# A change to a kernel

A Trainium2 kernel in raw Bass. Each change is traced through the code before it is run; then its result is given, and at the end why.

## The inputs

From the reference program:

~~~python
kernel_name = 'mk_vit_tower_d2_tok_img256_r4_5aeefe'
~~~

The reference program's inputs, by name, type and shape:

~~~text
x: float32 [128, 1, 84, 84]
L0_tok_weight: float32 [1600, 64]
L0_tok_bias: float32 [64]
L0_attn_Wq: float32 [64, 64]
L0_attn_Wk: float32 [64, 64]
L0_attn_Wv: float32 [64, 64]
L0_ffn_hl_w: float32 [4, 16, 64]
L0_ffn_hl_b: float32 [4, 16]
L0_ffn_wq: float32 [4, 4, 16, 16]
L0_ffn_wk: float32 [4, 16, 16]
L0_ffn_wv: float32 [4, 16, 16]
L0_ffn_gate_w: float32 [4, 4, 64]
L0_ffn_gate_b: float32 [4, 4]
L0_ffn_ln_g: float32 [16]
L0_ffn_ln_b: float32 [16]
L0_ffn_fc1_w: float32 [16, 16]
L0_ffn_fc1_b: float32 [16]
L0_ffn_fc2_w: float32 [16, 16]
L0_ffn_fc2_b: float32 [16]
L0_ffn_fnorm_g: float32 [16]
L0_ffn_fnorm_b: float32 [16]
L0_ffn_fgate_w: float32 [4, 64]
L1_attn_Wq: float32 [64, 64]
L1_attn_bq: float32 [64]
L1_attn_Wk: float32 [64, 64]
L1_attn_bk: float32 [64]
L1_attn_Wv: float32 [64, 64]
L1_attn_bv: float32 [64]
L1_attn_Wo: float32 [64, 64]
L1_attn_bo: float32 [64]
L1_ffn_W1: float32 [64, 256]
L1_ffn_b1: float32 [256]
L1_ffn_Wg: float32 [256, 8]
L1_ffn_bg: float32 [8]
L1_ffn_Wd: float32 [8, 256, 64]
L1_ffn_bd: float32 [8, 64]
~~~

## The kernel

This version passes the check below. Parts that the changes do not touch are left out, as marked.

~~~python
import concourse.bass as bass
from concourse import mybir
from contextlib import ExitStack
B, S, D = 128, 5, 64
PH, PW, SW = 64, 25, 12
PAIRS = (SW * (S - 1) + PW + 1) // 2
STEPS = SW // 2
NH, DH, NE = 4, 16, 4
NC = NE * NH
HID, E = 256, 8
KC = HID // 128
EPS, EPS_FFN = 1e-5, 1e-8
S0 = 3
S1 = S - S0
WARM_GATES = 42
WN = E * D + E
VW = 2 * D + NH
FW = VW + NE * NC
HALF = E // 2 * D
WA_N = E + HALF
ACT_TOKENS, DVE_TOKENS = (0, 2), (1, 3)
XCHUNKS = [(7, 9), (9, 12), (12, 18), (18, 24), (24, 30), (30, PAIRS), (0, 4), (4, 7)]
W_LAST = 2 * 2 * D
W_AT = [W_LAST + D, 0, 2 * D] + [W_LAST + D + 2 * D * (j - 2) for j in range(3, STEPS)]
WSPLIT = W_LAST
def table(*entries):
    at, found = 0, {}
    for name, count in entries:
        found[name] = (at, count)
        at += count
    return found, at
TOKB, N_TOKB = table(("tok_b", S * D), ("ones", 128))
WA, N_WA = table(("q", D), ("k", D), ("v", D), ("centre", D))
WB, N_WB = table(("hl_t", D + 1), ("hl", D), ("centre", D), ("mean", NH), ("bd_vt", D), ("bd_g", NE * NC), ("bd_q", NE * D),
                 ("bd_k", D), ("fc1", D), ("fc2", D), ("ln_g", 1), ("ln_b", 1), ("fn_g", 1), ("fn_b", 1),
                 ("fg_block", NH * NH), ("fg_t", NH))
WC, N_WC = table(("q", D), ("k", D), ("bk", 1), ("bq", 1), ("v", D), ("bv", 1), ("o_t", D), ("bo", D),
                 ("ones", 128), ("w1", HID))
ROWS, N_ROWS = table(("gate_b", NC), ("bg", E), ("first", E), ("ln_g", D), ("ln_b", D),
                     ("fn_g", D), ("fn_b", D))
def vit_tower_kernel(nc: bass.Bass, x: bass.AP, w_tok: bass.AP, tokb: bass.AP, ident_in: bass.AP, wa: bass.AP,
# ... lines 42 to 44 left out
    ALU = mybir.AluOpType
    ACT = mybir.ActivationFunctionType
    X = mybir.AxisListType.X
    ctx = ExitStack()
    with ctx:
        def sb(name, shape, dt=fp32):
            return ctx.enter_context(nc.sbuf_tensor(name, shape, dt))
        def sem(name):
            return ctx.enter_context(nc.semaphore(name))
# ... lines 54 to 59 left out
        wc_sb = sb("wc_sb", [D + 1, N_WC])
        rows_sb = sb("rows_sb", [128, N_ROWS])
        onehot_sb = sb("onehot_sb", [NH, NH, 128])
        bd_sb = sb("bd_sb", [S * E, S * D])
        gate_rows_sb = sb("gate_rows_sb", [128, NE, NE * D])
        wd_sb = sb("wd_sb", [128, KC, WN])
        a0_t1 = sb("a0_t1", [D, D])
        a0_u = sb("a0_u", [D, D])
# ... lines 68 to 145 left out
        fg = sb("fg", [B, S, NH])
        fgm = sb("fgm", [B, S])
        fge = sb("fge", [B, S, NH])
        fgr = sb("fgr", [B, S])
        gT = sb("gT", [128, KC, S, B])
        mlm = sb("mlm", [B, S])
        ml = sb("ml", [B, S, E])
        me = sb("me", [B, S, E])
        mt2 = sb("mt2", [B, S, E])
        msel = sb("msel", [B, S, E])
        mcm = sb("mcm", [B, S])
        mr = sb("mr", [B, S])
        mt = sb("mt", [B, S, E])
        wsel = sb("wsel", [B, S, E])
        wselT = sb("wselT", [S * E, B])
        yprod = sb("yprod", [B, S, E + 1, D])
        fin = sb("fin", [B, S, D])
        c_eps = sb("c_eps", [128, 1])
        c_epsf = sb("c_epsf", [128, 1])
        psum = ctx.enter_context(nc.psum_tensor("psum", [128, 8, 512], fp32))
        bank = [psum[:, i, :] for i in range(8)]
        def part(tile, tab, name, n=None):
            a, c = tab[name]
            return tile[0:n, a:a + c] if n else tile[:, a:a + c]
        wt_in = [sem("wt_in0"), sem("wt_in1")]
        x_in = [sem(f"x_in{m}") for m in range(len(XCHUNKS))]
        tokb_in = sem("tokb_in")
        ident_in_s = sem("ident_in_s")
        wa_in = sem("wa_in")
        wb_in = sem("wb_in")
        wc_in = sem("wc_in")
# ... lines 177 to 226 left out
        g_ready = sem("g_ready")
        gate_b_ready = sem("gate_b_ready")
        iszero_ready = sem("iszero_ready")
        sxc_mm = sem("sxc_mm")
        sxc_ready = sem("sxc_ready")
        yc_ready = sem("yc_ready")
        f1_ready = sem("f1_ready")
        gained = sem("gained")
        fo_ready = sem("fo_ready")
        fc1_ready = sem("fc1_ready")
        hT_ready = sem("hT_ready")
        fc2_ready = sem("fc2_ready")
        fgl_mm = sem("fgl_mm")
        w1_ready = sem("w1_ready")
        gT_ready = sem("gT_ready")
        mlog_ready = sem("mlog_ready")
        y_dve = sem("y_dve")
        y_act = sem("y_act")
        y_last = sem("y_last")
        yprod_act = sem("yprod_act")
        wsel_ready = sem("wsel_ready")
        wsel_turned = sem("wsel_turned")
        wselT_ready = sem("wselT_ready")
        base_ready = sem("base_ready")
        base_in = sem("base_in")
        fin_ready = sem("fin_ready")
        out_done = [sem("out_done0"), sem("out_done1")]
        dve_step = sem("dve_step")
        act_step = sem("act_step")
        pool_step = sem("pool_step")
        fix_step = sem("fix_step")
        block = ctx.enter_context(nc.Block())
        def over(ap, n, at):
            shape = list(ap.shape)
            return ap.unsqueeze(at).broadcast_to(shape[:at] + [n] + shape[at:])
        LO, HI = slice(0, S0), slice(S0, S)
        def gate_products(engine, s):
            n = (s + 1) * NE
            return engine.tensor_tensor(gprod[s][:, 0:n, :].rearrange("b k (f h) -> b k f h", h=NH),
                                        gt[:, 0:s + 1, :].rearrange("b t (e f h) -> b (t e) f h", e=NE, h=NH),
                                        over(fp[:, s, 0:s + 1, :].rearrange("b t (e h) -> b (t e) h", h=NH), NE, 2),
                                        ALU.mult)
        def mixed_products(engine, t):
            return engine.tensor_tensor(mixp[:, t, t:S, :].rearrange("b s (n d) -> b s n d", n=NH),
                                        over(sxv[:, t, D:2 * D].rearrange("b (n d) -> b n d", n=NH), S - t, 1),
                                        over(pc[:, t:S, t, :], DH, 3), ALU.mult)
        @block.sync
        def _(sp):
            def load_x(m):
                a, b = XCHUNKS[m]
                sp.dma_start(x_sb[:, a:b, :], x[:, a:b, :]).then_inc(x_in[m], 16)
            sp.dma_start(wt_sb[:, 0:WSPLIT], w_tok[:, 0:WSPLIT]).then_inc(wt_in[0], 16)
            load_x(0)
            sp.dma_start(wt_sb[:, WSPLIT:], w_tok[:, WSPLIT:]).then_inc(wt_in[1], 16)
            load_x(1)
            load_x(2)
            sp.dma_start(wa_sb[:, :], wa).then_inc(wa_in, 16)
            for m in range(3, len(XCHUNKS)):
                load_x(m)
            sp.dma_start(ident[:, :], ident_in).then_inc(ident_in_s, 16)
            sp.dma_start(wb_sb[:, :], wb).then_inc(wb_in, 16)
            sp.dma_start(wc_sb[:, :], wc).then_inc(wc_in, 16)
            sp.dma_start(rows_sb[:, :], rows).then_inc(rows_in, 16)
            sp.dma_start(onehot_sb[:, :, :], onehot).then_inc(onehot_in, 16)
            sp.dma_start(gate_rows_sb[:, :, :], gate_rows).then_inc(gate_rows_in, 16)
            sp.dma_start(bd_sb[:, :], bd).then_inc(bd_in, 16)
            sp.dma_start(wd_sb[:, :, :], wd).then_inc(wd_in, 16)
            for i, (a, b) in enumerate(((0, S - 1), (S - 1, S))):
                sp.wait_ge(fin_ready, i + 1)
                sp.dma_start(out[:, a:b, :], fin[:, a:b, :]).then_inc(out_done[i], 16)
            for i in range(2):
                sp.wait_ge(out_done[i], 16)
        @block.gpsimd
        def _(pool):
            G = nc.gpsimd
            MUL = ALU.mult
            pool.dma_start(tokb_sb[:, :], tokb).then_inc(tokb_in, 16)
            def attention(k, src):
                pool.wait_ge(h_ready, 2 * k - 1)
                pool.wait_ge(q_hi_ready, k)
                for s in range(S1):
                    last = G.tensor_tensor(prod[:, S0 + s, :, :], over(q_hi[:, s, :], S, 1), src[:, :, :], MUL)
                last.then_inc(sprod_hi, 1)
                if k == 2:
                    G.tensor_tensor(hb[:, :, :], h[:, :, :], over(a1_c[:, 1:1 + D], S, 1), ALU.add).then_inc(hb_ready, 1)
                pool.wait_ge(v_ready, k)
                pool.wait_ge(p_ready, k)
                for s in range(S0, S):
                    last = G.tensor_tensor(pvp[:, s, :, :], v_sb[:, :, :], over(p[:, s, :], D, 2), MUL)
                last.then_inc(pvp_hi, 1)
            attention(1, h)
            pool.wait_ge(rows_in, 16)
            for s in range(S):
                last = G.tensor_copy(gprod[s][:, (s + 1) * NE, :], part(rows_sb, ROWS, "gate_b"))
            last.then_inc(gate_b_ready, 1)
            pool.wait_ge(sxv_act, 2)
            pool.wait_ge(sxv_dve, 1)
            for i, s in enumerate((4, 3)):
                n = s + 1
                pool.wait_ge(fq_ready, i + 1)
                G.tensor_tensor(fprod[s][:, :, :].rearrange("b t (e c) -> b t e c", e=NE),
                                over(fq_hi[:, s - S0, :].rearrange("b (e c) -> b e c", e=NE), n, 1),
                                over(sxv[:, 0:n, 0:D], NE, 2), MUL).then_inc(fprod_ready, 1)
            G.tensor_scalar(iszero[:, :, :], sxv[:, :, 0:D], 0.0, None, ALU.is_equal).then_inc(iszero_ready, 1)
            pool.wait_ge(g_ready, 1)
            pool.wait_ge(fp_ready, 1)
            gate_products(G, 4).then_inc(gprod_ready, 1)
            pool.wait_ge(pc_ready, 1)
            for t in (2, 3, 4):
                mixed_products(G, t).then_inc(mixp_pool, 1)
            pool.wait_ge(gained, 1)
            pool.wait_ge(rstd_ready, 4)
            G.tensor_tensor(xh[:, :, :], f1g[:, :, :].rearrange("b s (n d) -> b (s n) d", n=NH),
                            over(rs[:, :], DH, 2), MUL).then_inc(pool_step, 1)
            pool.wait_ge(pool_step, 1)
            G.tensor_tensor(fo[:, :, :], xh[:, :, :].rearrange("b (s n) d -> b s (n d)", n=NH),
                            over(part(rows_sb, ROWS, "fn_b"), S, 1), ALU.add).then_inc(fo_ready, 1)
            attention(2, h)
        @block.tensor
        def _(pe):
            def mm(o, lhsT, rhs, start=True, stop=True, **k):
                return nc.tensor.matmul(o, lhsT, rhs, start=start, stop=stop, **k)
            def keep_warm(n, spare=7):
                for _ in range(n):
                    mm(bank[spare][:, :], idle[:, :], idle[:, 0:1].broadcast_to([128, 512]))
            def turn(k, src, wait_lo, n_lo, wait_hi, n_hi, hi_first=False):
                for lo in ((False, True) if hi_first else (True, False)):
                    pe.wait_ge(*((wait_lo, n_lo) if lo else (wait_hi, n_hi)))
                    for s in range(S)[LO if lo else HI]:
                        o = bank[1][0:D, s * B:(s + 1) * B] if lo else bank[2][0:D, (s - S0) * B:(s - S0 + 1) * B]
                        last = nc.tensor.transpose(o, src[:, s, :], ident[:, :])
                    last.then_inc(turned_lo if lo else turned_hi, 1)
            def attention(k, w, extra):
                n = 2 * D + extra
                pe.wait_ge(aT_hi, [0, 1, 5][k])
                for s in range(S0, S):
                    last = mm(bank[4][:, (s - S0) * n:(s - S0 + 1) * n], aT[0:D, s, :], w[:, 0:n])
                last.then_inc(qv_hi_mm, 1)
                pe.wait_ge(aT_lo, [0, 1, 5][k])
                for s in range(S0):
                    last = mm(bank[3][:, s * n:(s + 1) * n], aT[0:D, s, :], w[:, 0:n])
                last.then_inc(qv_lo_mm, 1)
            def attended_hi(k, residual):
                hi = bank[2][:, 0:S1 * D]
                mm(hi, ident[:, :], residual[:, HI, :], stop=False)
                pe.wait_ge(pvp_hi, k)
                for t in range(S):
                    last = mm(hi, ident[:, :], pvp[:, HI, t, :], start=False, stop=(t == S - 1))
                last.then_inc(h_hi_mm, 1)
            pe.wait_ge(idle_ready, 1)
# ... lines 377 to 380 left out
            order = [q for a, b in XCHUNKS for q in range(a, b)]
            chunk = {a: m for m, (a, _) in enumerate(XCHUNKS)}
            for i, q in enumerate(order):
                m, j = divmod(q, STEPS)
                if q in chunk:
# ... lines 386 to 499 left out
            for rows, bk in ((LO, 5), (HI, 6)):
                mm(bank[bk][:, 0:(rows.stop - rows.start) * D], ident[:, :], f1[:, rows, :], stop=False,
                   skip_group_check=True)
            for i, (rows, bk) in enumerate(((LO, 5), (HI, 6))):
                pe.wait_ge(hT_ready, i + 1)
                for j, s in enumerate(range(S)[rows]):
                    last = mm(bank[bk][:, j * D:(j + 1) * D], hT[:, s, :], fc2, start=False, skip_group_check=True)
                last.then_inc(fc2_ready, 1)
            keep_warm(4)
# ... lines 509 to 526 left out
            pe.wait_ge(h_hi, 2)
            mm(bank[7][:, 0:S * D], ident[:, :], h[:, :, :], stop=False)
            keep_warm(9, spare=0)
            turn(6, xa, xa_lo, 3, xa_hi, 3)
            keep_warm(1, spare=0)
            w1 = WC["w1"][0]
            pe.wait_ge(aT_lo, 6)
            for c in range(KC):
                mm(bank[3 + c][:, 0:S0 * B], wc_sb[:, w1 + c * 128:w1 + (c + 1) * 128], aT[:, LO, :]).then_inc(w1_ready, 1)
            pe.wait_ge(aT_hi, 6)
            for c in range(KC):
                mm(bank[5 + c][:, 0:S1 * B], wc_sb[:, w1 + c * 128:w1 + (c + 1) * 128], aT[:, HI, :]).then_inc(w1_ready, 1)
            pe.wait_ge(wd_in, 16)
            def output(o, s, a, b, start=True):
                for c in range(KC):
                    last = mm(o, gT[:, c, s, :], wd_sb[:, c, a:b], start=(start and c == 0), stop=(c == KC - 1),
                              skip_group_check=not start)
                return last
            for s in range(S):
                if s in (0, S0):
                    pe.wait_ge(gT_ready, 2 if s == 0 else 4)
                last = output(bank[1 + s][:, 0:WA_N], s, 0, WA_N)
            last.then_inc(mlog_ready, 1)
            for i, s in enumerate(DVE_TOKENS):
                last = output(bank[6][:, i * HALF:(i + 1) * HALF], s, WA_N, WN)
            last.then_inc(y_dve, 1)
            pe.wait_ge(wsel_ready, 1)
            turned_w = bank[1 + ACT_TOKENS[-1]][0:S * E, WA_N:WA_N + B]
            nc.tensor.transpose(turned_w, wsel[:, :, :].rearrange("b s e -> b (s e)"), ident[:, :]).then_inc(wsel_turned, 1)
            output(bank[0][:, 0:HALF], ACT_TOKENS[0], WA_N, WN)
            pe.wait_ge(wselT_ready, 1)
            pe.wait_ge(bd_in, 16)
            mm(bank[7][:, 0:S * D], wselT[:, :], bd_sb[:, :], start=False).then_inc(base_ready, 1)
            output(bank[0][:, HALF:2 * HALF], ACT_TOKENS[1], WA_N, WN).then_inc(y_act, 1)
            output(bank[S][:, WA_N:WA_N + 3 * D], S - 1, WA_N, WN - D)
            pe.wait_ge(base_in, 1)
            output(bank[7][:, S * D:(S + 1) * D], S - 1, WN - D, WN).then_inc(y_last, 1)
        @block.scalar
        def _(act):
            A = nc.scalar
            steps = [0]
            def inverse_std(k, out_, tmp, var, scale, eps):
                act.wait_ge(var_ready, k)
                A.activation(tmp, var, ACT.Ln, bias=eps[:, :], scale=scale).then_inc(act_step, 1)
                steps[0] += 1
                act.wait_ge(act_step, steps[0])
                A.activation(out_, tmp, ACT.Exp, scale=-0.5).then_inc(rstd_ready, 1)
            def evacuate(lo, k, g=None, b=None):
                act.wait_ge(turned_lo if lo else turned_hi, k)
                n = S0 if lo else S1
                src = bank[1 if lo else 2][0:D, 0:n * B].rearrange("d (s b) -> d s b", b=B)
                dst = aT[0:D, LO if lo else HI, :]
                if g is None:
                    A.copy(dst, src).then_inc(aT_lo if lo else aT_hi, 1)
                else:
                    A.activation(dst, src, ACT.Identity, scale=g, bias=b).then_inc(aT_lo if lo else aT_hi, 1)
            def exponent(k, out_, in_, scale=1.0):
                act.wait_ge(sc_ready, k)
                A.activation(out_, in_, ACT.Exp, scale=scale).then_inc(exp_ready, 1)
            def attention(k, k_var, extra):
                evacuate(False, [0, 1, 5][k])
                evacuate(True, [0, 1, 5][k])
                n = 2 * D + extra
                hi = bank[4][:, 0:S1 * n].rearrange("b (s c) -> b s c", c=n)
                lo = bank[3][:, 0:S0 * n].rearrange("b (s c) -> b s c", c=n)
                act.wait_ge(qv_hi_mm, k)
                A.copy(q_hi[:, :, :], hi[:, :, 0:D]).then_inc(q_hi_ready, 1)
                if k == 1:
                    A.preload_act_table_set("natural_log_exp_and_others")
                inverse_std(k_var, rstd[:, :], lnv[:, :], ag[:, :, 1], 1.0, c_eps)
                act.wait_ge(rstd_ready, k_var)
                for s in range(S0, S):
                    A.activation(v_sb[:, s, :], hi[:, s - S0, D:2 * D], ACT.Copy, scale=rstd[:, s:s + 1])
                if extra:
                    A.copy(ab_sb[:, HI, :], hi[:, :, 2 * D:n])
                act.wait_ge(prod_lo, k)
                if extra:
                    A.copy(ab_sb[:, LO, :], lo[:, :, 2 * D:n]).then_inc(v_ab, 1)
                for s in range(S0):
                    last = A.activation(v_sb[:, s, :], lo[:, s, D:2 * D], ACT.Copy, scale=rstd[:, s:s + 1])
                last.then_inc(v_ready, 1)
            A.preload_act_table_set("gelu_and_others")
            act.wait_ge(prep_mm, 1)
            A.copy(a0_t1[:, :], bank[3][0:D, 0:D]).then_inc(prep_cp, 1)
            act.wait_ge(prep_mm, 2)
            A.copy(a0_u[:, :], bank[3][0:D, 0:D]).then_inc(prep_cp, 1)
            act.wait_ge(prep_mm, 3)
            A.copy(a0_w[:, :], bank[3][0:D, 0:2 * D]).then_inc(prep_cp, 1)
            act.wait_ge(tok_done, 1)
            A.activation(h[:, :, :], bank[0][:, 0:S * D].rearrange("b (s d) -> b s d", d=D), ACT.Gelu).then_inc(h_ready, 1)
            act.wait_ge(prep_mm, 4)
            A.copy(f_r[:, :], bank[6][0:D, 0:FW - D + NE * D]).then_inc(prep_cp, 1)
            attention(1, 1, 0)
            act.wait_ge(prep_mm, 5)
            A.copy(wf[:, D:], bank[6][0:D + 1, 0:FW + NE * D])
            A.copy(wf[:, 0:D], part(wb_sb, WB, "hl")).then_inc(prep_cp, 1)
            act.wait_ge(prep_mm, 6)
            A.copy(a1_t1[:, :], bank[0][0:D, 0:D])
            A.copy(a1_y[:, :], bank[0][0:D, D:2 * D + 2])
            A.copy(a1_c[:, :], bank[0][:, 192:193 + D])
            A.copy(fgp[:, :, :, NH], over(bank[0][:, 300:300 + NH], S, 1)).then_inc(prep_cp, 1)
            exponent(1, p[:, :, :], sc[:, :, :])
            act.wait_ge(prep_mm, 7)
            A.copy(a1_w[:, D:], bank[0][0:D, D:2 * D + 2])
            A.copy(a1_u[:, :], bank[0][0:D, 0:D]).then_inc(prep_cp, 1)
            def take_hi(k):
                act.wait_ge(h_hi_mm, k)
                A.copy(h[:, HI, :], bank[2][:, 0:S1 * D].rearrange("b (s d) -> b s d", d=D)).then_inc(h_hi, 1)
            act.wait_ge(prep_mm, 8)
            A.copy(a1_w[:, 0:D], bank[0][0:D, 0:D])
            A.activation(fgw[:, :], part(wb_sb, WB, "fg_block", D), ACT.Copy,
                         scale=part(wb_sb, WB, "fn_g", D)).then_inc(prep_cp, 1)
            take_hi(1)
            inverse_std(2, rstd[:, :], lnv[:, :], ag[:, :, 1], 1.0, c_eps)
            evacuate(True, 2)
            act.wait_ge(sxv_mm, 2)
            sxv_b4 = bank[4][:, 0:2 * FW].rearrange("b (s c) -> b s c", c=FW)
            A.copy(sxv[:, 2:4, :], sxv_b4[:, :, 0:VW]).then_inc(sxv_act, 1)
            act.wait_ge(sxv_mm, 3)
            A.copy(sxv[:, 4, :], bank[5][:, 0:VW]).then_inc(sxv_act, 1)
            act.wait_ge(fq_mm, 1)
            A.copy(fq_hi[:, 1, :], bank[6][:, 0:NE * D]).then_inc(fq_ready, 1)
            A.copy(gt[:, 2:4, :], sxv_b4[:, :, VW:FW])
            A.copy(gt[:, 4, :], bank[5][:, VW:FW])
            act.wait_ge(fq_mm, 4)
            A.copy(fq_hi[:, 0, :], bank[1][:, 0:NE * D]).then_inc(fq_ready, 1)
            act.wait_ge(sxv_dve, 1)
            A.copy(gt[:, 0:2, :], bank[3][:, 0:2 * FW].rearrange("b (s c) -> b s c", c=FW)[:, :, VW:FW]
                   ).then_inc(g_ready, 1)
            act.wait_ge(sxc_mm, 1)
            A.copy(sxc[:, :, :], bank[7][0:NH, 0:S * D].rearrange("b (s d) -> b s d", s=S)).then_inc(sxc_ready, 1)
            act.wait_ge(resid_mm, 1)
            A.copy(resid[:, :, :], bank[5][:, 0:S * D].rearrange("b (s d) -> b s d", s=S)).then_inc(resid_ready, 1)
            exponent(2, fp[:, LO, 0:S0, :], fs[:, LO, 0:S0, :], scale=float(DH) ** 0.5)
            act.wait_ge(iszero_ready, 1)
            A.activation(iszero[:, :, :], iszero[:, :, :], ACT.Copy, accum_out=pads[:, :]).then_inc(pads_ready, 1)
            exponent(3, fp[:, HI, :, :], fs[:, HI, :, :], scale=float(DH) ** 0.5)
            exponent(4, gs[:, :, :], lb[:, :, :])
            act.wait_ge(y_mm, 1)
# ... lines 666 to 668 left out
            evacuate(True, 3, part(wb_sb, WB, "ln_g", D), part(wb_sb, WB, "ln_b", D))
            evacuate(False, 3, part(wb_sb, WB, "ln_g", D), part(wb_sb, WB, "ln_b", D))
            evacuate(True, 4)
            evacuate(False, 4)
            inverse_std(4, rs[:, :], ls[:, :], s2[:, :], 1.0 / DH, c_epsf)
            exponent(5, fge[:, :, :], fg[:, :, :])
            attention(2, 5, 2)
            exponent(6, p[:, :, :], sc[:, :, :], scale=float(D) ** -0.5)
            take_hi(2)
            inverse_std(6, rstd[:, :], lnv[:, :], ag[:, :, 1], 1.0, c_eps)
            act.wait_ge(rstd_ready, 6)
            A.preload_act_table_set("gelu_and_others")
            evacuate(True, 6)
            for c in range(KC):
                act.wait_ge(w1_ready, 1 + c)
                A.activation(gT[:, c, LO, :], bank[3 + c][:, 0:S0 * B].rearrange("p (s b) -> p s b", b=B),
                             ACT.Gelu).then_inc(gT_ready, 1)
            for c in range(KC):
                act.wait_ge(w1_ready, 3 + c)
                A.activation(gT[:, c, HI, :], bank[5 + c][:, 0:S1 * B].rearrange("p (s b) -> p s b", b=B),
                             ACT.Gelu).then_inc(gT_ready, 1)
            act.wait_ge(gT_ready, 4)
            A.preload_act_table_set("natural_log_exp_and_others")
            exponent(7, me[:, :, :], mt[:, :, :])
            act.wait_ge(wsel_ready, 1)
            def weigh(s, first, src):
                for e in range(E // 2):
                    last = A.activation(yprod[:, s, first + e, :], src[:, e * D:(e + 1) * D], ACT.Copy,
                                        scale=wsel[:, s, first + e:first + e + 1])
                return last
            act.wait_ge(wsel_turned, 1)
            A.copy(wselT[:, :], bank[1 + ACT_TOKENS[-1]][0:S * E, WA_N:WA_N + B]).then_inc(wselT_ready, 1)
            weigh(ACT_TOKENS[0], 0, bank[1 + ACT_TOKENS[0]][:, E:WA_N])
            act.wait_ge(base_ready, 1)
            A.copy(yprod[:, :, E, :], bank[7][:, 0:S * D].rearrange("b (s d) -> b s d", s=S)).then_inc(base_in, 1)
            weigh(ACT_TOKENS[1], 0, bank[1 + ACT_TOKENS[1]][:, E:WA_N])
            act.wait_ge(y_act, 1)
            for i, s in enumerate(ACT_TOKENS):
                weigh(s, E // 2, bank[0][:, i * HALF:(i + 1) * HALF]).then_inc(yprod_act, 1)
        @block.vector
        def _(dve):
            V = nc.vector
            MUL, ADD, SUB = ALU.mult, ALU.add, ALU.subtract
            steps = [0]
            def step(ins):
                steps[0] += 1
                ins.then_inc(dve_step, 1)
                return steps[0]
            def done(n):
                dve.wait_ge(dve_step, n)
            def link(ins):
                done(step(ins))
            V.memset(idle[:, :], 0.0).then_inc(idle_ready, 1)
            V.memset(aT[D:D + 1, :, :], 1.0)
# ... lines 723 to 725 left out
            V.memset(c_eps[:, :], EPS)
            link(V.memset(c_epsf[:, :], EPS_FFN))
            def statistics(k_var, k_hi=0):
                for s in range(S):
                    if k_hi and s == S0:
                        dve.wait_ge(h_hi, k_hi)
                    last = V.bn_stats(st[:, s, :], h[:, s, :])
                link(last)
                for s in range(S):
                    last = V.bn_aggr(ag[:, s, :], st[:, s, :])
                last.then_inc(var_ready, 1)
                dve.wait_ge(var_ready, k_var)
            def normalise(k_var, k_hi):
                statistics(k_var, k_hi)
                link(V.tensor_tensor(xc[:, :, :], h[:, :, :], over(ag[:, :, 0], D, 2), SUB))
                dve.wait_ge(rstd_ready, k_var)
                V.tensor_tensor(xa[:, LO, :], xc[:, LO, :], over(rstd[:, LO], D, 2), MUL).then_inc(xa_lo, 1)
                V.tensor_tensor(xa[:, HI, :], xc[:, HI, :], over(rstd[:, HI], D, 2), MUL).then_inc(xa_hi, 1)
            def evacuate_hi(k):
                dve.wait_ge(turned_hi, k)
                V.tensor_copy(aT[0:D, HI, :], bank[2][0:D, 0:S1 * B].rearrange("d (s b) -> d s b", b=B)
                              ).then_inc(aT_hi, 1)
            def attention(k, k_var, k_exp, residual):
                statistics(k_var)
                dve.wait_ge(qv_lo_mm, k)
                n = 2 * D if k == 1 else 2 * D + 2
                V.tensor_tensor(prod[:, LO, :, :],
                                over(bank[3][:, 0:S0 * n].rearrange("b (s c) -> b s c", c=n)[:, :, 0:D], S, 2),
                                over(h[:, :, :], S0, 1), MUL).then_inc(prod_lo, 1)
                dve.wait_ge(prod_lo, k)
                n_lo = step(V.tensor_reduce(sc[:, LO, :], prod[:, LO, :, :], X, ADD))
                dve.wait_ge(rstd_ready, k_var)
                n_rr = step(V.tensor_tensor(rr[:, :, :], over(rstd[:, :], S, 2), over(rstd[:, :], S, 1), MUL))
                if k == 2:
                    dve.wait_ge(v_ab, 1)
                    n = step(V.tensor_tensor(ab[:, :], ab_sb[:, :, 0], rstd[:, :], MUL))
                    n2 = step(V.tensor_tensor(ab2[:, :], ab_sb[:, :, 1], rstd[:, :], MUL))
                    done(n)
                    link(V.tensor_scalar(ab[:, :], ab[:, :], a1_c[:, 0:1], None, ADD))
                    n_rr = step(V.tensor_tensor(abst[:, :, :], over(ab[:, :], S, 2), over(ab2[:, :], S, 1), ADD))
                dve.wait_ge(sprod_hi, k)
                link(V.tensor_reduce(sc[:, HI, :], prod[:, HI, :, :], X, ADD))
                link(V.tensor_tensor(sc[:, :, :], sc[:, :, :], rr[:, :, :], MUL))
                if k == 2:
                    link(V.tensor_tensor(sc[:, :, :], sc[:, :, :], abst[:, :, :], ADD))
                link(V.tensor_reduce(mx[:, :], sc[:, :, :], X, ALU.max))
                V.tensor_tensor(sc[:, :, :], sc[:, :, :], over(mx[:, :], S, 2), SUB).then_inc(sc_ready, 1)
                dve.wait_ge(exp_ready, k_exp)
                link(V.tensor_reduce(sm[:, :], p[:, :, :], X, ADD))
                link(V.reciprocal(sm[:, :], sm[:, :]))
                scale = float(D) ** -0.5 if k == 1 else 1.0
                V.scalar_tensor_tensor(p[:, :, :], p[:, :, :], scale, over(sm[:, :], S, 2), MUL, MUL).then_inc(p_ready, 1)
                dve.wait_ge(p_ready, k)
                dve.wait_ge(v_ready, k)
                link(V.tensor_tensor(pvp[:, LO, :, :], over(v_sb[:, :, :], S0, 1), over(p[:, LO, :], D, 3), MUL))
                link(V.tensor_reduce(att[:, :, :], pvp[:, LO, :, :].rearrange("b s t d -> b s d t"), X, ADD))
                if k == 2:
                    dve.wait_ge(hb_ready, 1)
                return V.tensor_tensor(h[:, LO, :], residual[:, LO, :], att[:, :, :], ADD)
# ... lines 785 to 804 left out
            def score_sums(s):
                return V.tensor_reduce(fs[:, s, 0:s + 1, :].rearrange("b t c -> b (t c)"),
                                       fprod[s][:, :, :].rearrange("b t (c d) -> b (t c) d", d=DH), X, ADD)
            blocks = ((LO, S0), (HI, S))
            def by_key(t, g):
                return t[:, blocks[g][0], 0:blocks[g][1], :].rearrange("b s t c -> b s c t")
            def key_max(g):
                return V.tensor_reduce(fm[:, blocks[g][0], :], by_key(fs, g), X, ALU.max)
            def less_max(g):
                rows, n = blocks[g]
                V.tensor_tensor(fs[:, rows, 0:n, :], fs[:, rows, 0:n, :], over(fm[:, rows, :], n, 2), SUB
                                ).then_inc(sc_ready, 1)
            def key_sum(g):
                return V.tensor_reduce(fr[:, blocks[g][0], :], by_key(fp, g), X, ADD)
            def inverse(g):
                return V.reciprocal(fr[:, blocks[g][0], :], fr[:, blocks[g][0], :])
            def normal(g):
                rows, n = blocks[g]
                return V.tensor_tensor(fp[:, rows, 0:n, :], fp[:, rows, 0:n, :], over(fr[:, rows, :], n, 2), MUL)
            def gate_sums(s):
                return V.tensor_reduce(lg[:, s, :], gprod[s][:, :, :].rearrange("b k c -> b c k"), X, ADD)
# ... lines 826 to 875 left out
            def fix(ins):
                fixes[0] += 1
                ins.then_inc(fix_step, 1)
                dve.wait_ge(fix_step, fixes[0])
# ... lines 880 to 902 left out
            def by_gate(t):
                return t[:, :, :].rearrange("b s (e h) -> b s e h", h=NH)
# ... lines 905 to 951 left out
            link(V.tensor_tensor(f1g[:, :, :], xh_s, over(part(rows_sb, ROWS, "ln_g"), S, 1), MUL))
            V.tensor_tensor(f1[:, :, :], f1g[:, :, :], over(part(rows_sb, ROWS, "ln_b"), S, 1), ADD).then_inc(f1_ready, 1)
            dve.wait_ge(aT_lo, 3)
            n_m1T = [step(V.tensor_scalar(m1T[:, LO, :], aT[0:D, LO, :], 0.0, None, ALU.not_equal))]
            dve.wait_ge(f1_ready, 1)
            n_m1 = step(V.tensor_scalar(m1[:, :, :], f1[:, :, :], 0.0, None, ALU.not_equal))
            for i, (rows, bk) in enumerate(((LO, 3), (HI, 4))):
# ... lines 959 to 961 left out
                dve.wait_ge(fc1_ready, i + 1)
                done(n_m1T[i])
                n = rows.stop - rows.start
                V.scalar_tensor_tensor(hT[0:D, rows, :], bank[bk][0:D, 0:n * B].rearrange("d (s b) -> d s b", b=B),
                                       0.0, m1T[:, rows, :], ALU.max, MUL).then_inc(hT_ready, 1)
            n_y = []
            for i, (rows, bk) in enumerate(((LO, 5), (HI, 6))):
                dve.wait_ge(fc2_ready, i + 1)
                n = rows.stop - rows.start
                n_y.append(step(V.tensor_tensor(y_s[:, rows, :], bank[bk][:, 0:n * D].rearrange("b (s d) -> b s d", s=n),
                                                m1[:, rows, :], MUL)))
            n_s1, n_sq = [], []
            for i, g in enumerate(halves):
                done(n_y[i])
                n_s1.append(step(V.tensor_reduce(s1[:, g], y[:, g, :], X, ADD)))
            for i, g in enumerate(halves):
                done(n_s1[i])
                V.scalar_tensor_tensor(yc[:, g, :], over(s1[:, g], DH, 2), -1.0 / DH, y[:, g, :], MUL, ADD
                                       ).then_inc(yc_ready, 1)
            for i, g in enumerate(halves):
                dve.wait_ge(yc_ready, i + 1)
                n_sq.append(step(V.tensor_tensor(sq[:, g, :], yc[:, g, :], yc[:, g, :], MUL)))
            for i, g in enumerate(halves):
                done(n_sq[i])
                last = V.tensor_reduce(s2[:, g], sq[:, g, :], X, ADD)
            last.then_inc(var_ready, 1)
            V.tensor_tensor(f1g[:, :, :], yc[:, :, :].rearrange("b (s n) d -> b s (n d)", n=NH),
                            over(part(rows_sb, ROWS, "fn_g"), S, 1), MUL).then_inc(gained, 1)
            dve.wait_ge(rstd_ready, 4)
            dve.wait_ge(fgl_mm, 1)
            n_fgp = step(V.tensor_tensor(fgp[:, :, :, 0:NH],
                                         bank[0][:, 0:S * NC].rearrange("b (s f n) -> b s f n", s=S, f=NH),
                                         over(rs[:, :].rearrange("b (s n) -> b s n", n=NH), NH, 2), MUL))
            done(n_fgp)
            link(V.tensor_reduce(fg[:, :, :], fgp[:, :, :, :], X, ADD))
            link(V.tensor_reduce(fgm[:, :], fg[:, :, :], X, ALU.max))
            V.tensor_tensor(fg[:, :, :], fg[:, :, :], over(fgm[:, :], NH, 2), SUB).then_inc(sc_ready, 1)
            dve.wait_ge(exp_ready, 5)
            link(V.tensor_reduce(fgr[:, :], fge[:, :, :], X, ADD))
            link(V.reciprocal(fgr[:, :], fgr[:, :]))
            link(V.tensor_tensor(fge[:, :, :], fge[:, :, :], over(fgr[:, :], NH, 2), MUL))
            dve.wait_ge(fo_ready, 1)
            fo3 = fo[:, :, :].rearrange("b s (n d) -> b (s n) d", n=NH)
            link(V.tensor_tensor(yc[:, :, :], fo3, over(fge[:, :, :].rearrange("b s n -> b (s n)"), DH, 2), MUL))
            V.tensor_tensor(h[:, :, :], h[:, :, :], yc[:, :, :].rearrange("b (s n) d -> b s (n d)", n=NH), ADD
                            ).then_inc(h_ready, 1)
            dve.wait_ge(h_ready, 3)
            attention(2, 5, 6, hb).then_inc(h_ready, 1)
            dve.wait_ge(h_ready, 4)
            normalise(6, 2)
            evacuate_hi(6)
            dve.wait_ge(mlog_ready, 1)
            link(V.tensor_tensor(ml[:, :, :], psum[:, 1:1 + S, 0:E], over(part(rows_sb, ROWS, "bg"), S, 1), ADD))
            link(V.tensor_reduce(mlm[:, :], ml[:, :, :], X, ALU.max))
            V.tensor_tensor(mt[:, :, :], ml[:, :, :], over(mlm[:, :], E, 2), SUB).then_inc(sc_ready, 1)
            dve.wait_ge(sc_ready, 7)
            n_code = step(V.scalar_tensor_tensor(mt2[:, :, :], mt[:, :, :], 0.0, over(part(rows_sb, ROWS, "first"), S, 1),
                                                 ALU.is_equal, MUL))
            dve.wait_ge(exp_ready, 7)
            n_sum = step(V.tensor_reduce(mr[:, :], me[:, :, :], X, ADD))
            done(n_code)
            n_max = step(V.tensor_reduce(mcm[:, :], mt2[:, :, :], X, ALU.max))
            done(n_sum)
            n_rec = step(V.reciprocal(mr[:, :], mr[:, :]))
            done(n_max)
            n_sel = step(V.tensor_tensor(msel[:, :, :], mt2[:, :, :], over(mcm[:, :], E, 2), ALU.is_equal))
            done(n_sel)
            V.tensor_tensor(wsel[:, :, :], msel[:, :, :], over(mr[:, :], E, 2), MUL).then_inc(wsel_ready, 1)
            dve.wait_ge(wsel_ready, 1)
            def weigh(s, first, n, src):
                return step(V.tensor_tensor(yprod[:, s, first:first + n, :], src.rearrange("b (e c) -> b e c", e=n),
                                            over(wsel[:, s, first:first + n], D, 2), MUL))
            def expert_sums(s):
                return V.tensor_reduce(fin[:, s, :], yprod[:, s, :, :].rearrange("b e c -> b c e"), X, ADD)
            for s in DVE_TOKENS:
                weigh(s, 0, E // 2, bank[1 + s][:, E:WA_N])
            dve.wait_ge(y_dve, 1)
            for i, s in enumerate(DVE_TOKENS):
                n = weigh(s, E // 2, E // 2, bank[6][:, i * HALF:(i + 1) * HALF])
            dve.wait_ge(base_in, 1)
            done(n)
            for s in DVE_TOKENS:
                expert_sums(s)
            dve.wait_ge(y_last, 1)
            weigh(S - 1, 0, E - 1, bank[S][:, E:WN - D])
            n = weigh(S - 1, E - 1, 1, bank[7][:, S * D:(S + 1) * D])
            for i, s in enumerate(ACT_TOKENS):
                dve.wait_ge(yprod_act, i + 1)
                last = expert_sums(s)
            last.then_inc(fin_ready, 1)
            done(n)
            expert_sums(S - 1).then_inc(fin_ready, 1)
def kernel(**inputs):
    import numpy as np
    import concourse.bacc as _bacc
    from concourse import mybir as _mybir
    from concourse.bass_utils import run_bass_kernel_spmd as _run
    i = {k: np.asarray(v) for k, v in inputs.items()}
    f = np.float32
    x = i["x"][:, 0, :PH, :2 * PAIRS].reshape(B, PH, PAIRS, 2).transpose(3, 1, 2, 0).reshape(128, PAIRS, B)
    wt = i["L0_tok_weight"].reshape(PH, PW, D)
    tok = np.zeros((2, PH, D + STEPS * 2 * D), f)
    tok[0, :, W_LAST:W_LAST + D] = wt[:, PW - 1]
    for j in range(STEPS):
        for c in range(2):
            a = W_AT[j]
            tok[c, :, a:a + D] = wt[:, SW + 2 * j + c]
            tok[c, :, a + D:a + 2 * D] = wt[:, 2 * j + c]
    tok = tok.reshape(128, -1)
    def heads(w):
        m = np.zeros((NH, w.shape[1], NH, w.shape[2]), f)
        for n in range(NH):
            m[n, :, n, :] = w[n]
        return m.reshape(NH * w.shape[1], NH * w.shape[2])
    def same(w):
        return heads(np.broadcast_to(w, (NH, DH, DH)))
    def row(a, b):
        return np.concatenate([a, b.reshape(1, -1)], axis=0)
    def pack(tab, n, rows, **blocks):
        a = np.zeros((rows, n), f)
        for name, block in blocks.items():
            block = block if block.ndim == 2 else block.reshape(-1, 1)
            a[:block.shape[0], tab[name][0]:tab[name][0] + block.shape[1]] = block
        return a
    def all_rows(v):
        return np.broadcast_to(v.reshape(1, -1), (128, v.size))
    tokb = pack(TOKB, N_TOKB, 1, tok_b=np.tile(i["L0_tok_bias"], S)[None], ones=np.ones((1, 128), f))
    wa = pack(WA, N_WA, D, q=i["L0_attn_Wq"], k=i["L0_attn_Wk"], v=i["L0_attn_Wv"].T,
# ... lines 1090 to 1101 left out
    wb = pack(WB, N_WB, D + 1, hl_t=np.concatenate([hl, hb[:, None]], axis=1), hl=row(hl.T, hb),
# ... lines 1103 to 1106 left out
              fc1=row(same(i["L0_ffn_fc1_w"].T), np.tile(i["L0_ffn_fc1_b"], NH)),
              fc2=row(same(i["L0_ffn_fc2_w"].T), np.tile(i["L0_ffn_fc2_b"], NH)),
              ln_g=np.tile(i["L0_ffn_ln_g"], NH), ln_b=np.tile(i["L0_ffn_ln_b"], NH),
              fn_g=np.tile(i["L0_ffn_fnorm_g"], NH), fn_b=np.tile(i["L0_ffn_fnorm_b"], NH),
# ... lines 1111 to 1114 left out
    rows = pack(ROWS, N_ROWS, 128, gate_b=all_rows(i["L0_ffn_gate_b"].T), bg=all_rows(i["L1_ffn_bg"]),
                first=all_rows(np.arange(E, 0, -1, dtype=f)),
                ln_g=all_rows(np.tile(i["L0_ffn_ln_g"], NH)), ln_b=all_rows(np.tile(i["L0_ffn_ln_b"], NH)),
                fn_g=all_rows(np.tile(i["L0_ffn_fnorm_g"], NH)), fn_b=all_rows(np.tile(i["L0_ffn_fnorm_b"], NH)))
# ... lines 1119 to 1126 left out
    for name, a in (("x", x), ("w_tok", tok), ("tokb", tokb), ("ident", np.eye(128, dtype=f)), ("wa", wa), ("wb", wb),
# ... lines 1128 to 1130 left out
        args.append(nc.dram_tensor(f"in_{name}", a.shape, _mybir.dt.from_np(a.dtype), kind="ExternalInput").ap())
    args.append(nc.dram_tensor("out_0", (B, S, D), _mybir.dt.from_np(np.dtype(f)), kind="ExternalOutput").ap())
# ... lines 1133 to 1136 left out
~~~

## The check

Each version is built for the chip and then run in the instruction-level simulator with its race detector on. The run must end, and the outputs must be finite and agree with the reference within bounds. A version can fail by a data race, a semaphore race, a deadlock, NaN or inf, wrong values, a read of memory that it has not written, or a refusal by the build. The simulator fills memory that was never written with NaN and refuses most reads of bytes that still belong to an earlier tile.

## Change 1, to the kernel above

~~~diff
--- before.py
+++ after.py
@@ -18,7 +18,7 @@
 FW = VW + NE * NC
 HALF = E // 2 * D
 WA_N = E + HALF
-ACT_TOKENS, DVE_TOKENS = (0, 2), (1, 3)
+POOL_TOKENS, ACT_TOKEN, DVE_TOKEN = (0, 2), 3, 1
 XCHUNKS = [(7, 9), (9, 12), (12, 18), (18, 24), (24, 30), (30, PAIRS), (0, 4), (4, 7)]
 W_LAST = 2 * 2 * D
 W_AT = [W_LAST + D, 0, 2 * D] + [W_LAST + D + 2 * D * (j - 2) for j in range(3, STEPS)]
@@ -158,7 +158,9 @@
         mt = sb("mt", [B, S, E])
         wsel = sb("wsel", [B, S, E])
         wselT = sb("wselT", [S * E, B])
-        yprod = sb("yprod", [B, S, E + 1, D])
+        y_sb = sb("y_sb", [B, 2, 2, HALF])
+        yprod = sb("yprod", [B, S, E, D])
+        ysum = sb("ysum", [B, S, D])
         fin = sb("fin", [B, S, D])
         c_eps = sb("c_eps", [128, 1])
         c_epsf = sb("c_epsf", [128, 1])
@@ -239,7 +241,12 @@
         fgl_mm = sem("fgl_mm")
         w1_ready = sem("w1_ready")
         gT_ready = sem("gT_ready")
-        mlog_ready = sem("mlog_ready")
+        y_first = sem("y_first")
+        ml_ready = sem("ml_ready")
+        y_first_in = sem("y_first_in")
+        y_second_in = sem("y_second_in")
+        y_pool = sem("y_pool")
+        yprod_pool = sem("yprod_pool")
         y_dve = sem("y_dve")
         y_act = sem("y_act")
         y_last = sem("y_last")
@@ -247,8 +254,6 @@
         wsel_ready = sem("wsel_ready")
         wsel_turned = sem("wsel_turned")
         wselT_ready = sem("wselT_ready")
-        base_ready = sem("base_ready")
-        base_in = sem("base_in")
         fin_ready = sem("fin_ready")
         out_done = [sem("out_done0"), sem("out_done1")]
         dve_step = sem("dve_step")
@@ -342,6 +347,14 @@
             G.tensor_tensor(fo[:, :, :], xh[:, :, :].rearrange("b (s n) d -> b s (n d)", n=NH),
                             over(part(rows_sb, ROWS, "fn_b"), S, 1), ALU.add).then_inc(fo_ready, 1)
             attention(2, h)
+            pool.wait_ge(wsel_ready, 1)
+            pool.wait_ge(y_second_in, 1)
+            for i, s in enumerate(POOL_TOKENS):
+                for half in range(2):
+                    e = slice(half * E // 2, (half + 1) * E // 2)
+                    last = G.tensor_tensor(yprod[:, s, e, :], y_sb[:, i, half, :].rearrange("b (e c) -> b e c", c=D),
+                                           over(wsel[:, s, e], D, 2), MUL)
+                last.then_inc(yprod_pool, 1)
         @block.tensor
         def _(pe):
             def mm(o, lhsT, rhs, start=True, stop=True, **k):
@@ -545,22 +558,23 @@
             for s in range(S):
                 if s in (0, S0):
                     pe.wait_ge(gT_ready, 2 if s == 0 else 4)
-                last = output(bank[1 + s][:, 0:WA_N], s, 0, WA_N)
-            last.then_inc(mlog_ready, 1)
-            for i, s in enumerate(DVE_TOKENS):
-                last = output(bank[6][:, i * HALF:(i + 1) * HALF], s, WA_N, WN)
-            last.then_inc(y_dve, 1)
+                output(bank[1 + s][:, 0:WA_N], s, 0, WA_N).then_inc(y_first, 1)
+            for i, s in enumerate(POOL_TOKENS):
+                last = output(bank[0][:, i * HALF:(i + 1) * HALF], s, WA_N, WN)
+            last.then_inc(y_pool, 1)
+            output(bank[6][:, 0:HALF], DVE_TOKEN, WA_N, WN).then_inc(y_dve, 1)
+            pe.wait_ge(ml_ready, 1)
+            output(bank[S][:, WA_N:WA_N + 3 * D], S - 1, WA_N, WN - D).then_inc(y_dve, 1)
+            pe.wait_ge(y_first_in, 1)
             pe.wait_ge(wsel_ready, 1)
-            turned_w = bank[1 + ACT_TOKENS[-1]][0:S * E, WA_N:WA_N + B]
+            turned_w = bank[1 + POOL_TOKENS[-1]][0:S * E, WA_N:WA_N + B]
             nc.tensor.transpose(turned_w, wsel[:, :, :].rearrange("b s e -> b (s e)"), ident[:, :]).then_inc(wsel_turned, 1)
-            output(bank[0][:, 0:HALF], ACT_TOKENS[0], WA_N, WN)
+            pe.wait_ge(yprod_act, 1)
+            output(bank[1 + ACT_TOKEN][:, 0:HALF], ACT_TOKEN, WA_N, WN).then_inc(y_act, 1)
+            output(bank[7][:, S * D:(S + 1) * D], S - 1, WN - D, WN, start=False)
             pe.wait_ge(wselT_ready, 1)
             pe.wait_ge(bd_in, 16)
-            mm(bank[7][:, 0:S * D], wselT[:, :], bd_sb[:, :], start=False).then_inc(base_ready, 1)
-            output(bank[0][:, HALF:2 * HALF], ACT_TOKENS[1], WA_N, WN).then_inc(y_act, 1)
-            output(bank[S][:, WA_N:WA_N + 3 * D], S - 1, WA_N, WN - D)
-            pe.wait_ge(base_in, 1)
-            output(bank[7][:, S * D:(S + 1) * D], S - 1, WN - D, WN).then_inc(y_last, 1)
+            mm(bank[7][:, 0:S * D], wselT[:, :], bd_sb[:, :], start=False).then_inc(y_last, 1)
         @block.scalar
         def _(act):
             A = nc.scalar
@@ -689,22 +703,24 @@
                              ACT.Gelu).then_inc(gT_ready, 1)
             act.wait_ge(gT_ready, 4)
             A.preload_act_table_set("natural_log_exp_and_others")
+            for i, s in enumerate(POOL_TOKENS):
+                act.wait_ge(y_first, s + 1)
+                last = A.copy(y_sb[:, i, 0, :], bank[1 + s][:, E:WA_N])
+            last.then_inc(y_first_in, 1)
             exponent(7, me[:, :, :], mt[:, :, :])
+            act.wait_ge(y_pool, 1)
+            A.copy(y_sb[:, :, 1, :], bank[0][:, 0:2 * HALF].rearrange("b (s c) -> b s c", s=2)).then_inc(y_second_in, 1)
+            def weigh(first, src):
+                for e in range(E // 2):
+                    last = A.activation(yprod[:, ACT_TOKEN, first + e, :], src[:, e * D:(e + 1) * D], ACT.Copy,
+                                        scale=wsel[:, ACT_TOKEN, first + e:first + e + 1])
+                return last
             act.wait_ge(wsel_ready, 1)
-            def weigh(s, first, src):
-                for e in range(E // 2):
-                    last = A.activation(yprod[:, s, first + e, :], src[:, e * D:(e + 1) * D], ACT.Copy,
-                                        scale=wsel[:, s, first + e:first + e + 1])
-                return last
+            weigh(0, bank[1 + ACT_TOKEN][:, E:WA_N]).then_inc(yprod_act, 1)
             act.wait_ge(wsel_turned, 1)
-            A.copy(wselT[:, :], bank[1 + ACT_TOKENS[-1]][0:S * E, WA_N:WA_N + B]).then_inc(wselT_ready, 1)
-            weigh(ACT_TOKENS[0], 0, bank[1 + ACT_TOKENS[0]][:, E:WA_N])
-            act.wait_ge(base_ready, 1)
-            A.copy(yprod[:, :, E, :], bank[7][:, 0:S * D].rearrange("b (s d) -> b s d", s=S)).then_inc(base_in, 1)
-            weigh(ACT_TOKENS[1], 0, bank[1 + ACT_TOKENS[1]][:, E:WA_N])
+            A.copy(wselT[:, :], bank[1 + POOL_TOKENS[-1]][0:S * E, WA_N:WA_N + B]).then_inc(wselT_ready, 1)
             act.wait_ge(y_act, 1)
-            for i, s in enumerate(ACT_TOKENS):
-                weigh(s, E // 2, bank[0][:, i * HALF:(i + 1) * HALF]).then_inc(yprod_act, 1)
+            weigh(E // 2, bank[1 + ACT_TOKEN][:, 0:HALF]).then_inc(yprod_act, 1)
         @block.vector
         def _(dve):
             V = nc.vector
@@ -1010,8 +1026,11 @@
             dve.wait_ge(h_ready, 4)
             normalise(6, 2)
             evacuate_hi(6)
-            dve.wait_ge(mlog_ready, 1)
-            link(V.tensor_tensor(ml[:, :, :], psum[:, 1:1 + S, 0:E], over(part(rows_sb, ROWS, "bg"), S, 1), ADD))
+            dve.wait_ge(y_first, S)
+            dve.wait_ge(y_first_in, 1)
+            V.tensor_tensor(ml[:, :, :], psum[:, 1:1 + S, 0:E], over(part(rows_sb, ROWS, "bg"), S, 1), ADD
+                            ).then_inc(ml_ready, 1)
+            dve.wait_ge(ml_ready, 1)
             link(V.tensor_reduce(mlm[:, :], ml[:, :, :], X, ALU.max))
             V.tensor_tensor(mt[:, :, :], ml[:, :, :], over(mlm[:, :], E, 2), SUB).then_inc(sc_ready, 1)
             dve.wait_ge(sc_ready, 7)
@@ -1032,25 +1051,29 @@
                 return step(V.tensor_tensor(yprod[:, s, first:first + n, :], src.rearrange("b (e c) -> b e c", e=n),
                                             over(wsel[:, s, first:first + n], D, 2), MUL))
             def expert_sums(s):
-                return V.tensor_reduce(fin[:, s, :], yprod[:, s, :, :].rearrange("b e c -> b c e"), X, ADD)
-            for s in DVE_TOKENS:
-                weigh(s, 0, E // 2, bank[1 + s][:, E:WA_N])
+                return step(V.tensor_reduce(ysum[:, s, :], yprod[:, s, :, :].rearrange("b e c -> b c e"), X, ADD))
+            base = bank[7][:, 0:S * D].rearrange("b (s d) -> b s d", s=S)
+            weigh(DVE_TOKEN, 0, E // 2, bank[1 + DVE_TOKEN][:, E:WA_N])
             dve.wait_ge(y_dve, 1)
-            for i, s in enumerate(DVE_TOKENS):
-                n = weigh(s, E // 2, E // 2, bank[6][:, i * HALF:(i + 1) * HALF])
-            dve.wait_ge(base_in, 1)
+            n = weigh(DVE_TOKEN, E // 2, E // 2, bank[6][:, 0:HALF])
             done(n)
-            for s in DVE_TOKENS:
-                expert_sums(s)
+            expert_sums(DVE_TOKEN)
+            dve.wait_ge(yprod_pool, 1)
+            expert_sums(POOL_TOKENS[0])
+            dve.wait_ge(y_dve, 2)
+            weigh(S - 1, 0, E - 1, bank[S][:, E:WN - D])
+            dve.wait_ge(yprod_pool, 2)
+            expert_sums(POOL_TOKENS[1])
             dve.wait_ge(y_last, 1)
-            weigh(S - 1, 0, E - 1, bank[S][:, E:WN - D])
             n = weigh(S - 1, E - 1, 1, bank[7][:, S * D:(S + 1) * D])
-            for i, s in enumerate(ACT_TOKENS):
-                dve.wait_ge(yprod_act, i + 1)
-                last = expert_sums(s)
-            last.then_inc(fin_ready, 1)
+            dve.wait_ge(yprod_act, 2)
+            n_sum = expert_sums(ACT_TOKEN)
             done(n)
-            expert_sums(S - 1).then_inc(fin_ready, 1)
+            n = expert_sums(S - 1)
+            done(n_sum)
+            V.tensor_tensor(fin[:, 0:S - 1, :], base[:, 0:S - 1, :], ysum[:, 0:S - 1, :], ADD).then_inc(fin_ready, 1)
+            done(n)
+            V.tensor_tensor(fin[:, S - 1, :], base[:, S - 1, :], ysum[:, S - 1, :], ADD).then_inc(fin_ready, 1)
 def kernel(**inputs):
     import numpy as np
     import concourse.bacc as _bacc
~~~

### Trace

1. The diff, hunk by hunk.
   - Constants: `POOL_TOKENS = (0, 2)`, `ACT_TOKEN = 3`, `DVE_TOKEN = 1`; token 4 stays separate.
   - SBUF: new `y_sb` [128,2,2,256] and `ysum` [128,5,64]; `yprod` loses its ninth expert slot.
   - Semaphores: adds `y_first`, `ml_ready`, `y_first_in`, `y_second_in`, `y_pool`, `yprod_pool`; drops `mlog_ready`, `base_ready`, `base_in`.
   - Pool: four products from `y_sb` and `wsel` into `yprod`.
   - PE: outputs into banks 0, 6, 5, 4, 7, transpose into bank 3, base matmul last.
   - ACT: copies banks 1, 3, 0 to `y_sb`; weighs token 3 only; no longer copies bank 7.
   - DVE: `ml_ready`, new order of sums into `ysum`, final adds of bank 7 and `ysum` into `fin`.

2. Sizes: E = 8, D = 64, HALF = 256, WA_N = 264, WN = 520. `y_sb` is 4096 B per partition; `yprod` shrinks by 5·64·4 = 1280 B and `ysum` adds 1280 B. Net growth is 4 KiB; the total cannot be formed because allocations are left out. Semaphores grow by three, six for three.

3. First outputs. `output(bank[1 + s][:, 0:WA_N], s, 0, WA_N).then_inc(y_first, 1)` writes banks 1 to 5, columns 0:264. For s=0 `gT_ready` ≥ 2 frees banks 3 and 4; for s=3 `gT_ready` ≥ 4 frees 5 and 6. Banks 1 and 2 held the turned `xa`, whose evacuations were awaited by `aT_lo` and `aT_hi` ≥ 6. All `y_first` increments come from PE, whose matmuls complete in program order by the Trainium skill's TensorE page, so value s+1 means token s has landed. ACT waits 1 for token 0 and 3 for token 2: exactly banks 1 and 3.

4. Can ACT's copies of banks 1 and 3 meet another engine there? PE has moved to banks 2, 4, 5, then 0 and 6. DVE's `ml` reads banks 1 to 5, but only after `y_first` ≥ 5 and `y_first_in` ≥ 1, the increment on the second ACT copy in a FIFO engine. That added wait closes the ACT/DVE bank conflict.

5. Second halves for Pool. Bank 0 receives token 0 in 0:256 and token 2 in 256:512. The second group's start clears bits across the bank, but the first group is already complete, so its data stay. Earlier bank 0 contents were warm-up results from PE, and DVE's `fgp` read precedes the h that PE awaited. ACT waits `y_pool` ≥ 1 and copies 512 columns into `y_sb[:, :, 1, :]`, shape [128,2,256] on both sides. No later PE write touches bank 0.

6. Pool operands: half=0 gives `slice(0,4)`, half=1 gives `slice(4,8)`. Destination, rearranged `y_sb` and broadcast `wsel` are all [128,4,64], all in SBUF, which GpSimd may access. `y_second_in` follows both first-half copies on ACT; `wsel_ready` covers `wsel`. The increment sits on the second product of each token. Each Q7 core takes its own partitions in order, so completion on all cores covers the first product as well. The products read nothing another Pool instruction just wrote.

7. Bank 5. After `ml_ready` ≥ 1 PE writes columns 264:456 from weights 264:456. Its start flag clears bits, not bytes, so columns 8:264 remain. DVE waits `y_dve` ≥ 2 before reading 8:456 = 448 = 7·64. Bank 6 is `y_dve` 1. Both increments are PE's in order, so the waits are not ambiguous. ACT does not touch bank 5 now.

8. Transpose into bank 3. PE waits `y_first_in` and `wsel_ready`; the latter follows `ml`. It writes partitions 0:40, columns 264:392. ACT reads the same range after `wsel_turned`. DVE is then in bank 2, 6 or 5, so no reader shares bank 3.

9. Bank 4. ACT's `weigh(0, bank[4][:, E:WA_N])` increments `yprod_act` to 1; PE waits for 1 before overwriting 0:256 with the second half. The increment is on the fourth activation, so all four reads are finished. ACT reads again after `y_act`; the second `weigh` raises `yprod_act` to 2, which DVE awaits. Writes go to expert slots 0:4 then 4:8 of token 3.

10. Is there a cycle? PE's transpose needs `wsel_ready`, from DVE, whose chain needs `exponent(7)` on ACT. ACT reaches it after `y_first` ≥ 3, independent of DVE. ACT's `y_pool` wait is met by matmuls issued before `ml_ready`. PE then waits `yprod_act` 1, which ACT reaches after `wsel_ready` alone, before its `wsel_turned` wait; the transpose was issued before PE's wait. PE issues the bank 4 output before waiting `wselT_ready`, and ACT copies `wselT` before waiting `y_act`. Pool needs only ACT and DVE events that precede DVE's `yprod_pool` wait. Every wait has a producer ahead of it.

11. Bank 7 is the sharp place: `output(bank[7][:, S * D:(S + 1) * D], S - 1, WN - D, WN, start=False)` now has no starting matmul. Might it add to stale warm-up data in 320:384, left by `keep_warm` with `spare=7`? The earlier `mm(bank[7][:, 0:S * D], ident, h, stop=False)` starts a group. The Trainium skill's PSUM page states that this clears bits over the whole 2 KiB bank on written quadrants; the output has 128 partitions, so all four. Bits become set only at 0:320. Later warm-ups printed use `spare=0`, and all printed PE lines from there are contiguous with no other bank 7 write before that output. So c=0 overwrites 320:384 and c=1 accumulates.

12. Conversely, does that output disturb the open base group in 0:320? With `start=False` it clears nothing, so the last matmul adds Σ wsel·bd onto h as before. Setting stop has no hardware effect by the same page. `skip_group_check=not start` is True for the interposed output; how a bypassed matmul inside an open group is tracked is not visible, a small residue.

13. DVE tail. Token 1 products on banks 2 and 6 end with `done(n)`, then its sum. Token 0 sums after `yprod_pool` 1, token 2 after 2, token 3 after `yprod_act` 2. After `y_last`, which is on PE's last matmul, DVE reads 320:384 of bank 7 into slot 7 of token 4; `done(n)` precedes its sum. `done(n_sum)` covers ordered sums 0 to 3 before `fin[:, 0:4]`; the later `done(n)` covers token 4. Each final add has one PSUM input. Nothing writes bank 7 after `y_last`, and ACT is confined to bank 4.

14. Values: every token sums eight weighted outputs and adds h plus weighted bias once, formerly the ninth slot. `fin_ready` still counts 1 for tokens 0 to 3 and 2 for token 4, matching the two output DMAs. Each yprod slot is written: Pool 0 and 2, DVE 1 and 4, ACT 3.

15. Weighing these, no printed fault remains. Riskiest is the unstarted bank 7 output, closed by the h matmul's whole-bank bit clear; next is the shared read of banks 1 and 3, closed by `dve.wait_ge(y_first_in, 1)`. The residue is group bookkeeping and the left-out lines. A pass is forecast.

Verdict before the run: it passes the check (chance of passing: 87 in 100).

### Result

The version passed the check.

## Why change 1 passed

A near version failed with a data race:

~~~text
PsumBankConflict: PSUM bank conflict (core 0): DVE READ(psum) and the earlier PE WRITE(psum) both use PSUM bank 5, partitions 0-31, and nothing orders them: the earlier instruction is PE instruction #330 and engine DVE is only synchronized with PE instructions through #322.
Prior Instruction I-528 :  PE Matmult out=[dt.float32@psum_set+2824:[[4096, 128], [1, 192]]] in=[dt.float32@wd_sb_set+784:[[1040, 128], [1, 192]], dt.float32@gT_set+1152:[[1280, 128], [1, 128]]] start_tensor_calc=False stop_tensor_calc=True tile_size=(128, 128) tile_position=(0, 0)  update:S[y_dve]++1
[cut]
~~~

From that version to this one:

~~~diff
--- before.py
+++ after.py
@@ -243,4 +243,5 @@
         gT_ready = sem("gT_ready")
         y_first = sem("y_first")
+        ml_ready = sem("ml_ready")
         y_first_in = sem("y_first_in")
         y_second_in = sem("y_second_in")
@@ -563,4 +564,5 @@
             last.then_inc(y_pool, 1)
             output(bank[6][:, 0:HALF], DVE_TOKEN, WA_N, WN).then_inc(y_dve, 1)
+            pe.wait_ge(ml_ready, 1)
             output(bank[S][:, WA_N:WA_N + 3 * D], S - 1, WA_N, WN - D).then_inc(y_dve, 1)
             pe.wait_ge(y_first_in, 1)
@@ -1027,5 +1029,7 @@
             dve.wait_ge(y_first, S)
             dve.wait_ge(y_first_in, 1)
-            link(V.tensor_tensor(ml[:, :, :], psum[:, 1:1 + S, 0:E], over(part(rows_sb, ROWS, "bg"), S, 1), ADD))
+            V.tensor_tensor(ml[:, :, :], psum[:, 1:1 + S, 0:E], over(part(rows_sb, ROWS, "bg"), S, 1), ADD
+                            ).then_inc(ml_ready, 1)
+            dve.wait_ge(ml_ready, 1)
             link(V.tensor_reduce(mlm[:, :], ml[:, :, :], X, ALU.max))
             V.tensor_tensor(mt[:, :, :], ml[:, :, :], over(mlm[:, :], E, 2), SUB).then_inc(sc_ready, 1)
~~~

The place most easily broken is PSUM bank 5. DVE's `ml` add reads `psum[:, 1:1 + S, 0:E]`, banks 1 to 5. PE then issues `output(bank[S][:, WA_N:WA_N + 3 * D], S - 1, WA_N, WN - D)`, a write to columns 264 to 455 of the same bank. The columns are disjoint, yet the Trainium skill's PSUM page says two engines on one bank and quadrant collide even at different addresses.

Before the change this write came after `pe.wait_ge(wsel_ready, 1)`, which DVE raises after `ml`. The change moves it ahead of that wait, so it needs its own order: `.then_inc(ml_ready, 1)` on the add and `pe.wait_ge(ml_ready, 1)` before the write.

The near version lacks both. Its message names a DVE read and PE instruction #330, a 192-column write to bank 5 that increments `y_dve`; DVE is synchronised only through #322. The written matmul is this output's last. The message does not print the DVE instruction. Eight matmuls, for banks 0, 6 and 5, follow the first outputs up to #330, so #322 is the last first output, which `dve.wait_ge(y_first, S)` awaits. The read is therefore the `ml` add, since the weighing read of bank 5 follows `dve.wait_ge(y_dve, 2)`. DVE's own `dve.wait_ge(ml_ready, 1)` replaces the `link` before the max.

The trace in hindsight. Step 7 decides it: it names `ml_ready` before the second write to bank 5 and `y_dve` 2 before DVE's later read, though it treats the clearing of bits more than the bank conflict that the wait prevents. Step 4 covers the ACT and DVE reads.

Step 11 needs none of the left-out lines: the printed start matmul of `h` clears the bank's bits, and the PE lines after it are all printed. Step 12's doubt about group bookkeeping is settled for the check by the pass; nothing on a chip was run. Step 2's space total could not be formed; the build accepted it.

To carry over. When a matmul into part of a PSUM bank is moved ahead of a wait that followed another engine's read of that bank, check that a new wait orders the two, even where their columns are disjoint.
